# Reordering of the projection prologue in the fast path: PSUM banks for projections, early first energies, hand-over between images, and DMA queue for q

A Trainium2 kernel in Tile, reviewed for correctness before it was run.

## The reference

~~~python
import numpy as np
import jax
import jax.numpy as jnp
def _softmax(x, axis=-1):
    return jax.nn.softmax(x, axis=axis)
def _gelu(x):
    return jax.nn.gelu(x, approximate=True)
def _silu(x):
    return jax.nn.silu(x)
def _sigmoid(x):
    return jax.nn.sigmoid(x)
def _layernorm(x, axis=-1, eps=1e-5):
    m = jnp.mean(x, axis=axis, keepdims=True)
    v = jnp.var(x, axis=axis, keepdims=True)
    return (x - m) / jnp.sqrt(v + eps)
def _scatter_add(tgt, idx, src, axis=0):
    return tgt.at[idx].add(src)
def _segment_sum(src, seg, n):
    return jax.ops.segment_sum(src, seg, n)
kernel_name = 'mk_conv_seq_d1_conv_nhwc256_79adce'
def setup_inputs(seed: int = 0):
    np.random.seed(seed)
    _w = jnp.asarray
    def _rec_inputs():
        import jax
        import jax.numpy as jnp
        _gk = jax.random.key(seed)
        x = -0.0002928 + 1 * jax.random.normal(jax.random.fold_in(_gk, 1), (4, 64, 64, 256), jnp.float32)
        return x
    x = _rec_inputs()
    def _L0_conv_setup():
        import jax, jax.numpy as jnp
        import numpy as np
        key = jax.random.key(seed)
        ks = jax.random.split(key, 8)
        B, W, H, C = (4, 64, 64, 256)
        C2 = C // 2
        s = 0.05
        x = jax.random.normal(ks[0], (B, W, H, C), dtype=jnp.float32)
        Wq = jax.random.normal(ks[1], (C, C2), dtype=jnp.float32) * s
        bq = jax.random.normal(ks[2], (C2,), dtype=jnp.float32) * s
        Wk = jax.random.normal(ks[3], (C, C2), dtype=jnp.float32) * s
        bk = jax.random.normal(ks[4], (C2,), dtype=jnp.float32) * s
        Wv = jax.random.normal(ks[5], (C, C), dtype=jnp.float32) * s
        bv = jax.random.normal(ks[6], (C,), dtype=jnp.float32) * s
        gamma = jnp.array([0.5], dtype=jnp.float32)
        return {'x': x, 'Wq': Wq, 'bq': bq, 'Wk': Wk, 'bk': bk, 'Wv': Wv, 'bv': bv, 'gamma': gamma}
    _L0_conv_all = _L0_conv_setup()
    _L0_conv_in = {k: v for k, v in _L0_conv_all.items() if k in ('Wq', 'bq', 'Wk', 'bk', 'Wv', 'bv', 'gamma', )}
    del _L0_conv_all
    return {
        "x": x,
        "L0_conv_Wq": _L0_conv_in["Wq"],
        "L0_conv_bq": _L0_conv_in["bq"],
        "L0_conv_Wk": _L0_conv_in["Wk"],
        "L0_conv_bk": _L0_conv_in["bk"],
        "L0_conv_Wv": _L0_conv_in["Wv"],
        "L0_conv_bv": _L0_conv_in["bv"],
        "L0_conv_gamma": _L0_conv_in["gamma"],
    }
def reference(x, L0_conv_Wq, L0_conv_bq, L0_conv_Wk, L0_conv_bk, L0_conv_Wv, L0_conv_bv, L0_conv_gamma):
    import jax
    import jax.numpy as jnp
    def _L0_conv_ref(x, Wq, bq, Wk, bk, Wv, bv, gamma):
        import jax, jax.numpy as jnp
        import numpy as np
        B, W, H, C = x.shape
        N = W * H
        q = jnp.einsum('bwhc,cd->bwhd', x, Wq) + bq
        k = jnp.einsum('bwhc,cd->bwhd', x, Wk) + bk
        v = jnp.einsum('bwhc,cd->bwhd', x, Wv) + bv
        pq = q.reshape(B, -1, N)
        pk = k.reshape(B, -1, N)
        pv = v.reshape(B, -1, N)
        energy = jnp.einsum('bcn,bcm->bnm', pq, pk)
        attention = jax.nn.softmax(energy, axis=-1)
        out = jnp.einsum('bcm,bnm->bcn', pv, attention)
        out = out.reshape(B, W, H, C)
        return gamma * out + x
    def _gn(v, G=32, eps=1e-5):
        B_, H_, W_, C_ = v.shape
        g = v.reshape(B_, H_, W_, G, C_ // G)
        m = jnp.mean(g, axis=(1, 2, 4), keepdims=True)
        s = jnp.var(g, axis=(1, 2, 4), keepdims=True)
        return ((g - m) / jnp.sqrt(s + eps)).reshape(v.shape)
    def _ln_c(v, eps=1e-6):
        m = jnp.mean(v, axis=-1, keepdims=True)
        s = jnp.var(v, axis=-1, keepdims=True)
        return (v - m) / jnp.sqrt(s + eps)
    def _ln_t(v, eps=1e-5):
        m = jnp.mean(v, axis=-1, keepdims=True)
        s = jnp.var(v, axis=-1, keepdims=True)
        return (v - m) / jnp.sqrt(s + eps)
    def _to_tokens(v):
        B_, H_, W_, C_ = v.shape
        return v.reshape(B_, H_ * W_, C_)
    def _from_tokens(t, like):
        return t.reshape(like.shape)
    x = _L0_conv_ref(x, L0_conv_Wq, L0_conv_bq, L0_conv_Wk, L0_conv_bk, L0_conv_Wv, L0_conv_bv, L0_conv_gamma)
    return x
~~~

## The kernel before

This version passed the check below.

~~~python
from contextlib import ExitStack
from itertools import cycle
import concourse.bass as bass
import concourse.tile as tile
from concourse import mybir
from concourse.masks import make_identity
from concourse._compat import with_exitstack
F32 = mybir.dt.float32
F32R = mybir.dt.float32r
I32 = mybir.dt.int32
AF = mybir.ActivationFunctionType
ALU = mybir.AluOpType
AX = mybir.AxisListType
PSUM = bass.MemoryType.PSUM
DRAM = bass.MemoryType.DRAM
@with_exitstack
def kernel_body(
    ctx: ExitStack,
    tc: tile.TileContext,
    x: bass.AP,
    wq: bass.AP,
    bq: bass.AP,
    wk: bass.AP,
    bk: bass.AP,
    wv: bass.AP,
    bv: bass.AP,
    gamma: bass.AP,
    out: bass.AP,
):
    nc = tc.nc
    B, W, H, C = x.shape
    P = 128
    N = W * H
    C2 = C // 2
    NM = N // P
    KC = C // P
    NI = NM // 2
    Z_LOW, Z_HIGH = 2.0**-60, 2.0**80
    assert (C, C2, N, KC) == (256, P, 4096, 2)
    def columns(t, nb):
        return t.rearrange("b w h c -> b (w h c)").rearrange(
            "b (a s g f) -> b g a s f", a=P, s=2, f=nb
        )
    XB = 256
    xv, ov = columns(x, XB), columns(out, XB)
    const = ctx.enter_context(tc.tile_pool(name="const", bufs=1))
    def load_x(pool, b, g):
        t = pool.tile([P, 2, XB], F32, tag="x", name=f"x_{b}_{g}")
        nc.sync.dma_start(t, xv[b, g])
        return t
    ident = const.tile([P, P], F32, name="ident")
    make_identity(nc, ident)
    ones = const.tile([P, P], F32, name="ones")
    nc.vector.memset(ones, 1.0)
    wqk_sb = const.tile([P, KC, 2 * C2], F32, name="wqk_sb")
    nc.scalar.dma_start(wqk_sb[:, :, :C2], wq.rearrange("(k p) d -> p k d", p=P))
    nc.scalar.dma_start(wqk_sb[:, :, C2:], wk.rearrange("(k p) d -> p k d", p=P))
    wv_sb = const.tile([P, KC, C], F32, name="wv_sb")
    nc.scalar.dma_start(wv_sb, wv.rearrange("(k p) e -> p k e", p=P))
    bqk_sb = const.tile([P, 2 * C2], F32, name="bqk_sb")
    nc.scalar.dma_start(bqk_sb[:, :C2], bq.partition_broadcast(P))
    nc.scalar.dma_start(bqk_sb[:, C2:], bk.partition_broadcast(P))
    bv_sb = const.tile([P, KC], F32, name="bv_sb")
    for eh in range(KC):
        nc.scalar.dma_start(bv_sb[:, eh : eh + 1], bv[eh * P : (eh + 1) * P].unsqueeze(1))
    gam = const.tile([P, 1], F32, name="gam")
    nc.scalar.dma_start(gam, gamma.partition_broadcast(P))
    class Projection:
        def __init__(self, b, xpool, psum, xt_out, qk_out, v_out):
            self.b, self.xpool, self.psum = b, xpool, psum
            self.xt_out, self.qk_out, self.v_out = xt_out, qk_out, v_out
            self.xs, self.xt = {}, {}
        def load(self, g):
            if g < NI and g not in self.xs:
                self.xs[g] = load_x(self.xpool, self.b, g)
        def transposed(self, i):
            for g in range(i, i + 3):
                self.load(g)
            pool, tag = self.psum()
            tp = pool.tile([P, KC, 2, P], F32, tag=tag, name=f"xt_{self.b}_{i}")
            for k in range(KC):
                for s in range(2):
                    nc.tensor.transpose(
                        tp[:, k, s, :],
                        self.xs[i][:, s, k * P : (k + 1) * P],
                        ident,
                    )
            self.xt[i] = self.xt_out(i)
            nc.scalar.copy(self.xt[i], tp)
        def qk(self, i):
            pool, tag = self.psum()
            qk = pool.tile([P, 2, 2 * C2], F32, tag=tag, name=f"qk_{self.b}_{i}")
            for s in range(2):
                for k in range(KC):
                    nc.tensor.matmul(
                        qk[:, s, :],
                        self.xt[i][:, k, s, :],
                        wqk_sb[:, k, :],
                        start=(k == 0),
                        stop=(k == KC - 1),
                    )
            for dst, o in self.qk_out(i):
                w = dst.shape[2]
                nc.vector.tensor_tensor(
                    dst,
                    qk[:, :, o : o + w],
                    bqk_sb[:, o : o + w].unsqueeze(1).to_broadcast([P, 2, w]),
                    ALU.add,
                )
        def v(self, i):
            pool, tag = self.psum()
            vp = pool.tile([P, KC, C], F32, tag=tag, name=f"v_{self.b}_{i}")
            for eh in range(KC):
                for k in range(KC):
                    nc.tensor.matmul(
                        vp[:, eh, :],
                        wv_sb[:, k, eh * P : (eh + 1) * P],
                        self.xt[i][:, k].rearrange("p s a -> p (s a)"),
                        start=(k == 0),
                        stop=(k == KC - 1),
                    )
            to, bias, scale = self.v_out(i)
            for eh in range(KC):
                nc.scalar.activation(
                    to[:, eh, :],
                    vp[:, eh, :],
                    AF.Identity,
                    bias=bias[:, eh : eh + 1],
                    scale=scale,
                )
    NB = 256
    NJ = NB // P
    NG = N // NB
    NU = NM // 4
    STEPS = NG * NU
    LOOK = 3
    LAG = 1
    E = 2.0**-12
    UPPER = 1.0 - 2.0**-13
    again = const.tile([P, 1], I32, name="again")
    zall = const.tile([P, B * NG, NJ], F32, name="zall")
    bv4_sb = const.tile([P, KC], F32, name="bv4_sb")
    nc.scalar.mul(bv4_sb, bv_sb, 1.0 / E)
    with ExitStack() as fast:
        fast.enter_context(tc.manual_schedule())
        pool = lambda name, bufs, **kw: fast.enter_context(
            tc.tile_pool(name=name, bufs=bufs, **kw)
        )
        xpool, xtpool, qkv = pool("xpool", 3), pool("xtpool", LAG + 2), pool("qkv", 1)
        ppool, work, kpool = pool("ppool", 2), pool("work", 2), pool("kpool", 3)
        dram = pool("dram", 2, space=DRAM)
        ps_s = pool("ps_s", 2, space=PSUM)
        ps_o = pool("ps_o", 1, space=PSUM)
        ps_t = pool("ps_t", 1, space=PSUM)
        vh = qkv.tile([P, NM, C + 2], F32R, tag="vh", name="vh")
        vl = qkv.tile([P, NM, C + 2], F32R, tag="vl", name="vl")
        vd = qkv.tile([P, NM, C], F32R, tag="vd", name="vd")
        for t in (vh, vl):
            nc.vector.tensor_copy(t[:, :, C:], ones[:, : 2 * NM].rearrange("p (m t) -> p m t", t=2))
        images, qd, kf, units, loads, now = [], {}, {}, {}, {}, {}
        tags = cycle("ab")
        active = []
        def start(pieces):
            active.append(pieces)
            next(pieces)
        def proceed():
            for pieces in list(active):
                if next(pieces, StopIteration) is StopIteration:
                    active.remove(pieces)
        def image(b):
            def xt_out(i):
                return xtpool.tile([P, KC, 2, P], F32, tag="xt", name=f"xts_{b}_{i}")
            def qk_out(i):
                now["qk"] = work.tile([P, 2, 2 * C2], F32, tag="qk", name=f"qks_{b}_{i}")
                return ((now["qk"], 0),)
            def v_out(i):
                now["v4"] = work.tile([P, KC, C], F32, tag="v4", name=f"v4_{b}_{i}")
                return now["v4"], bv4_sb, 1.0 / E
            images.append(Projection(b, xpool, lambda: (ps_s, next(tags)), xt_out, qk_out, v_out))
            for g in range(NG):
                qd[b, g] = dram.tile([P, NJ, P], F32, tag=f"qd{g}", name=f"qd_{b}_{g}")
            for t in range(NU):
                kf[b, t] = dram.tile([P, 2, 2, 3 * P], F32R, tag=f"kf{t}", name=f"kf_{b}_{t}")
        def halved(f, x):
            h = f[:, :, 0, :]
            nc.scalar.activation(h, x, AF.Identity, scale=UPPER / 64)
            for j, s, op in ((1, -64.0, ALU.add), (2, 64.0 * (1.0 + E), ALU.subtract)):
                nc.vector.scalar_tensor_tensor(
                    f[:, :, j, :], h.bitcast(F32), s, x, ALU.mult, op
                )
        def project_qk(b, i):
            images[b].qk(i)
            x = now["qk"]
            for s in range(2):
                nc.sync.dma_start(qd[b, i // 2 + NG // 2 * s][:, i % 2, :], x[:, s, :C2])
            f = kpool.tile([P, 2, 3, P], F32R, tag="f", name=f"f_{b}_{i}", bufs=2)
            halved(f, x[:, :, C2:])
            nc.gpsimd.dma_start(kf[b, i // 2][:, i % 2], f.rearrange("p s j d -> p s (j d)"))
        def project_v(b, i):
            images[b].v(i)
            v4 = now["v4"]
            m = slice(2 * i, 2 * i + 2)
            h = vh[:, m, :C]
            nc.scalar.activation(h, v4, AF.Identity, scale=UPPER * E)
            for t, f in ((vl, 1.0 / E), (vd, 1.0 / E + 1.0)):
                nc.vector.scalar_tensor_tensor(
                    t[:, m, :C], h.bitcast(F32), -f, v4, ALU.mult, ALU.add
                )
        def load_q(b, g):
            t = work.tile([P, NJ, P], F32, tag="qr", name=f"qr_{b}_{g}")
            nc.sync.dma_start(t, qd[b, g])
            loads[b, "qr", g] = t
        def halve_q(b, g):
            t = work.tile([P, NJ, 3, P], F32R, tag="q", name=f"q_{b}_{g}")
            halved(t, loads.pop((b, "qr", g)))
            loads[b, "q", g] = t
        def load_k(b, u):
            if u < STEPS:
                t = kpool.tile([P, 4, 3, P], F32R, tag="k", name=f"k_{b}_{u}")
                nc.gpsimd.dma_start(t.rearrange("p (i s) f d -> p i s (f d)", s=2), kf[b, u % NU])
                loads[b, "k", u] = t
        def energy(b, u, k):
            g, t = divmod(u, NU)
            if k == 0:
                x = ppool.tile([P, 4, NB], F32, tag="x", name=f"x_{b}_{u}", bufs=3)
                y = ppool.tile([P, 4, NB], F32, tag="y", name=f"y_{b}_{u}")
                units[b, u] = x, y
            x, y = units[b, u]
            q, kt = loads[b, "q", g], loads[b, "k", u]
            sa = ps_s.tile([P, 2, NJ, P], F32, tag="a", name=f"sa_{b}_{u}_{k}")
            sb = ps_s.tile([P, 2, NJ, P], F32, tag="b", name=f"sb_{b}_{u}_{k}")
            for i in range(2):
                for to, f, first, last in ((sa, 0, True, False), (sa, 1, False, True), (sb, 2, True, True)):
                    nc.tensor.matmul(
                        to[:, i], kt[:, 2 * k + i, f, :], q[:, :, f, :], start=first, stop=last
                    )
            for to, sp, scale in ((x, sa, (1.0 + E) / E), (y, sb, -1.0 / E)):
                nc.scalar.activation(
                    to[:, 2 * k : 2 * k + 2, :],
                    sp.rearrange("p i j d -> p i (j d)"),
                    AF.Exp,
                    scale=scale,
                )
        def join(b, u):
            x, y = units[b, u]
            nc.vector.tensor_tensor(x, x, y, ALU.mult)
            units[b, u] = x
        def upper(b, u):
            h = ppool.tile([P, 4, NB], F32R, tag="h", name=f"h_{b}_{u}", bufs=3)
            nc.scalar.activation(h, units[b, u], AF.Identity, scale=UPPER)
            units[b, u] = units[b, u], h
        def halves(b, u):
            x, h = units[b, u]
            l = ppool.tile([P, 4, NB], F32R, tag="l", name=f"l_{b}_{u}")
            nc.vector.tensor_tensor(l, x, h.bitcast(F32), ALU.subtract)
            d = ppool.tile([P, 4, NB], F32R, tag="d", name=f"d_{b}_{u}")
            nc.vector.scalar_tensor_tensor(
                d, h.bitcast(F32), 1.0 + E, x, ALU.mult, ALU.subtract
            )
            units[b, u] = h, l, d
        def attend(b, u, j):
            g, t = divmod(u, NU)
            if t == j == 0:
                now["acc"] = [
                    ps_o.tile([P, C + 2], F32, tag=f"a{j}", name=f"a{j}_{b}_{g}")
                    for j in range(NJ)
                ]
                now["bb"] = ps_o.tile([P, NJ, C], F32, tag="bb", name=f"bb_{b}_{g}")
            h, l, d = units[b, u]
            a, bb = now["acc"][j], now["bb"]
            n = slice(j * P, (j + 1) * P)
            for out_, left, right in ((a, h, vh), (a, l, vl), (bb[:, j, :], d, vd)):
                for i in range(4):
                    m = 2 * t + i // 2 + NI * (i % 2)
                    nc.tensor.matmul(
                        out_,
                        left[:, i, n],
                        right[:, m, :],
                        start=(t == i == 0 and (left is h or left is d and j == 0)),
                        stop=(t == NU - 1 and i == 3 and left is not h),
                        skip_group_check=True,
                    )
            if t == NU - 1 and j == NJ - 1:
                now["o"] = work.tile([P, NJ, C], F32, tag="o", name=f"o_{b}_{g}")
                nc.scalar.copy(now["o"], bb)
        def whole(b, g):
            o = now["o"]
            for j in range(NJ):
                a = now["acc"][j]
                nc.vector.tensor_copy(zall[:, b * NG + g, j : j + 1], a[:, C : C + 1])
            for j in range(NJ):
                a = now["acc"][j]
                nc.vector.scalar_tensor_tensor(
                    o[:, j, :], a[:, :C], 1.0 + E, o[:, j, :], ALU.mult, ALU.add
                )
        def finish(b, g, o, xr):
            yield
            r = work.tile([P, NJ], F32, tag="r", name=f"r_{b}_{g}")
            nc.vector.reciprocal(r, zall[:, b * NG + g, :])
            nc.vector.tensor_tensor(r, r, gam.to_broadcast([P, NJ]), ALU.mult)
            for j in range(NJ):
                nc.scalar.activation(
                    o[:, j, :], o[:, j, :], AF.Identity, scale=r[:, j : j + 1]
                )
            yield
            yield
            tp = ps_t.tile([P, 2, NB], F32, tag="t", name=f"ot_{b}_{g}")
            for s in range(2):
                for j in range(NJ):
                    nc.tensor.transpose(
                        tp[:, s, j * P : (j + 1) * P], o[:, j, s * P : (s + 1) * P], ident
                    )
            yield
            nc.vector.tensor_tensor(xr, xr, tp, ALU.add)
            nc.gpsimd.dma_start(ov[b, g], xr)
        image(0)
        for b in range(B):
            pr = images[b]
            pr.transposed(0)
            for i in range(NI):
                if i + 1 < NI:
                    pr.transposed(i + 1)
                if i == NI - 1:
                    for k in range(2):
                        energy(b, 0, k)
                project_qk(b, i)
                if i == NI - 4:
                    load_q(b, 0)
                    load_k(b, 0)
                if i == NI - 3:
                    halve_q(b, 0)
                    load_k(b, 1)
                if i >= LAG:
                    project_v(b, i - LAG)
                proceed()
            load_k(b, 2)
            join(b, 0)
            upper(b, 0)
            for k in range(2):
                energy(b, 1, k)
            load_k(b, 3)
            for i in range(NI - LAG, NI):
                project_v(b, i)
            halves(b, 0)
            join(b, 1)
            upper(b, 1)
            for k in range(2):
                energy(b, 2, k)
            load_k(b, 4)
            for u in range(STEPS):
                g, t = divmod(u, NU)
                ahead = u + LOOK
                if ahead // NU + 1 < NG and ahead % NU == 3:
                    load_q(b, ahead // NU + 1)
                if u == STEPS - NU and b + 1 < B:
                    image(b + 1)
                if u >= STEPS - 2 and b + 1 < B:
                    images[b + 1].load(u - STEPS + 2)
                if t == NU - 3:
                    loads[b, "x", g] = load_x(xpool, b, g)
                for k in range(2):
                    if ahead < STEPS:
                        energy(b, ahead, k)
                    if k == 0 and u + 2 < STEPS:
                        join(b, u + 2)
                        upper(b, u + 2)
                load_k(b, ahead + 2)
                proceed()
                if u + 1 < STEPS:
                    halves(b, u + 1)
                if ahead // NU + 1 < NG and ahead % NU == 5:
                    halve_q(b, ahead // NU + 1)
                for j in range(NJ):
                    attend(b, u, j)
                if t == NU - 1:
                    whole(b, g)
                    start(finish(b, g, now["o"], loads.pop((b, "x", g))))
                proceed()
        while active:
            proceed()
    zs = const.tile([P, 1], F32, name="zs")
    zf = zall.rearrange("p n j -> p (n j)")
    ok = const.tile([P, B * NG * NJ], F32, name="ok")
    nc.vector.tensor_scalar(ok, zf, Z_LOW, None, ALU.is_ge)
    nc.vector.scalar_tensor_tensor(ok, zf, Z_HIGH, ok, ALU.is_le, ALU.mult)
    nc.vector.tensor_reduce(zs, ok, AX.X, ALU.min)
    nc.vector.tensor_scalar(zs, zs, 0.5, None, ALU.is_lt)
    with tc.tile_pool(name="ps_z", bufs=1, space=PSUM) as ps_z:
        zp = ps_z.tile([P, 1], F32, name="zp")
        nc.tensor.matmul(zp, ones, zs, start=True, stop=True)
        nc.vector.tensor_copy(again, zp)
    NB = 512
    NG = N // NB
    NJ = NB // P
    NP = NM // 2
    xg, og = columns(x, NB), columns(out, NB)
    with tc.If(nc.values_load(again[0:1, 0:1]) > 0), ExitStack() as general:
        pool = lambda name, bufs, **kw: general.enter_context(
            tc.tile_pool(name=name, bufs=bufs, **kw)
        )
        xpool, xtpool, qkv = pool("gx", 2), pool("gxt", 2), pool("gqkv", 1)
        ppool, work = pool("gp", NP + 2), pool("gw", 1)
        ps_s = pool("gs", 2, space=PSUM)
        ps_t = pool("gt", 2, space=PSUM)
        ps_o = pool("go", 1, space=PSUM)
        for b in range(B):
            pvT = qkv.tile([P, NM, C], F32, tag="pvT", name=f"gpvT_{b}")
            pq = qkv.tile([P, NM, P], F32, tag="pq", name=f"gpq_{b}")
            pk = qkv.tile([P, NM, P], F32, tag="pk", name=f"gpk_{b}")
            pqf = pq.rearrange("p j d -> p (j d)")
            pr = Projection(
                b,
                xpool,
                lambda: (ps_t, "t"),
                lambda i: xtpool.tile([P, KC, 2, P], F32, tag="xt", name=f"gxt_{b}_{i}"),
                lambda i: ((pq[:, i::NI, :], 0), (pk[:, i::NI, :], C2)),
                lambda i: (pvT[:, 2 * i : 2 * i + 2, :], bv_sb, 1.0),
            )
            for i in range(NI):
                pr.transposed(i)
                pr.qk(i)
                pr.v(i)
            for g in range(NG):
                ps = []
                mx = work.tile([P, 2, NB], F32, tag="mx", name=f"gmx_{b}_{g}")
                for t in range(NP):
                    sp = ps_s.tile([P, 2, NB], F32, tag="s", name=f"gs_{b}_{g}_{t}")
                    for h in range(2):
                        nc.tensor.matmul(
                            sp[:, h, :],
                            pk[:, 2 * t + h, :],
                            pqf[:, g * NB : (g + 1) * NB],
                            start=True,
                            stop=True,
                        )
                    p = ppool.tile([P, 2, NB], F32, tag="p", name=f"gp_{b}_{g}_{t}")
                    nc.scalar.copy(p, sp)
                    ps.append(p)
                    nc.vector.tensor_tensor(mx, mx if t else p, p, ALU.max)
                m1 = work.tile([P, NB], F32, tag="m1", name=f"gm1_{b}_{g}")
                nc.vector.tensor_tensor(m1, mx[:, 0, :], mx[:, 1, :], ALU.max)
                tp = ps_t.tile([P, NJ, P], F32, tag="t", name=f"gmt_{b}_{g}")
                for j in range(NJ):
                    nc.tensor.transpose(tp[:, j, :], m1[:, j * P : (j + 1) * P], ident)
                cm = work.tile([P, NJ], F32, tag="cm", name=f"gcm_{b}_{g}")
                nc.vector.tensor_reduce(cm, tp, AX.X, ALU.max)
                diag = work.tile([P, NJ, P], F32, tag="diag", name=f"gdiag_{b}_{g}")
                nc.vector.tensor_tensor(
                    diag,
                    ident.unsqueeze(1).to_broadcast([P, NJ, P]),
                    cm.unsqueeze(2).to_broadcast([P, NJ, P]),
                    ALU.mult,
                )
                sb = ps_t.tile([P, NB], F32, tag="t", name=f"gsb_{b}_{g}")
                nc.tensor.matmul(
                    sb, ones, diag.rearrange("p j n -> p (j n)"), start=True, stop=True
                )
                shift = work.tile([P, NB], F32, tag="shift", name=f"gshift_{b}_{g}")
                nc.vector.tensor_copy(shift, sb)
                ssum = work.tile([P, 2, NB], F32, tag="ssum", name=f"gssum_{b}_{g}")
                acc = [
                    ps_o.tile([P, NB], F32, tag=f"o{s}", name=f"go{s}_{b}_{g}")
                    for s in range(2)
                ]
                for t, p in enumerate(ps):
                    nc.vector.tensor_tensor(
                        p, p, shift.unsqueeze(1).to_broadcast([P, 2, NB]), ALU.subtract
                    )
                    nc.scalar.activation(p, p, AF.Exp)
                    if t == 0:
                        nc.vector.tensor_copy(ssum, p)
                    else:
                        nc.vector.tensor_tensor(ssum, ssum, p, ALU.add)
                    for h in range(2):
                        for s in range(2):
                            nc.tensor.matmul(
                                acc[s],
                                pvT[:, 2 * t + h, s * P : (s + 1) * P],
                                p[:, h, :],
                                start=(t == h == 0),
                                stop=(2 * t + h == NM - 1),
                            )
                xr = xpool.tile([P, 2, NB], F32, tag="xr", name=f"gxr_{b}_{g}")
                nc.sync.dma_start(xr, xg[b, g])
                nc.vector.tensor_tensor(ssum[:, 0, :], ssum[:, 0, :], ssum[:, 1, :], ALU.add)
                zb = ps_t.tile([P, NB], F32, tag="t", name=f"gzb_{b}_{g}")
                nc.tensor.matmul(zb, ones, ssum[:, 0, :], start=True, stop=True)
                r = work.tile([P, NB], F32, tag="r", name=f"gr_{b}_{g}")
                nc.vector.reciprocal(r, zb)
                for s in range(2):
                    y = work.tile([P, NB], F32, tag="y", name=f"gy_{b}_{g}_{s}")
                    nc.vector.scalar_tensor_tensor(y, r, gam, acc[s], ALU.mult, ALU.mult)
                    nc.vector.tensor_tensor(xr[:, s, :], xr[:, s, :], y, ALU.add)
                nc.sync.dma_start(og[b, g], xr)
_INS = [
    "x", "L0_conv_Wq", "L0_conv_bq", "L0_conv_Wk", "L0_conv_bk",
    "L0_conv_Wv", "L0_conv_bv", "L0_conv_gamma",
]
_OUT = (4, 64, 64, 256)
def kernel(**inputs):
    import numpy as _np
    import concourse.bacc as _bacc
    from concourse.bass_utils import run_bass_kernel_spmd as _run
    nc = _bacc.Bacc("TRN2", target_bir_lowering=False, num_devices=1)
    arrays, args = {}, []
    for name in _INS:
        a = _np.ascontiguousarray(inputs[name])
        arrays[f"in_{name}_dram"] = a
        args.append(
            nc.dram_tensor(
                f"in_{name}_dram", a.shape, mybir.dt.from_np(a.dtype), kind="ExternalInput"
            ).ap()
        )
    args.append(nc.dram_tensor("out_0_dram", _OUT, F32, kind="ExternalOutput").ap())
    with tile.TileContext(nc) as tc:
        kernel_body(tc, *args)
    r = _run(nc, [arrays], core_ids=[0])
    return r.results[0]["out_0_dram"]
~~~

## The change

The change overlaps each image's projection with the start of its attention and with the tail of the image before. From trip 3 the projections rotate through the output and transpose banks, which attention is not yet using. This leaves the `ps_s` banks free for the first three energy units, which `begin` spreads over trips 8 to 15. The next image's first transposes and first q/k projection move to the end of the current image, and the q spill moves to the GpSimd DMA queue.

~~~diff
--- before.py
+++ after.py
@@ -73,9 +73,9 @@
         def load(self, g):
             if g < NI and g not in self.xs:
                 self.xs[g] = load_x(self.xpool, self.b, g)
         def transposed(self, i):
-            for g in range(i, i + 3):
+            for g in range(i, i + 2):
                 self.load(g)
             pool, tag = self.psum()
             tp = pool.tile([P, KC, 2, P], F32, tag=tag, name=f"xt_{self.b}_{i}")
             for k in range(KC):
@@ -133,9 +133,8 @@
     NG = N // NB
     NU = NM // 4
     STEPS = NG * NU
     LOOK = 3
-    LAG = 1
     E = 2.0**-12
     UPPER = 1.0 - 2.0**-13
     again = const.tile([P, 1], I32, name="again")
     zall = const.tile([P, B * NG, NJ], F32, name="zall")
@@ -145,9 +144,9 @@
         fast.enter_context(tc.manual_schedule())
         pool = lambda name, bufs, **kw: fast.enter_context(
             tc.tile_pool(name=name, bufs=bufs, **kw)
         )
-        xpool, xtpool, qkv = pool("xpool", 3), pool("xtpool", LAG + 2), pool("qkv", 1)
+        xpool, xtpool, qkv = pool("xpool", 3), pool("xtpool", 3), pool("qkv", 1)
         ppool, work, kpool = pool("ppool", 2), pool("work", 2), pool("kpool", 3)
         dram = pool("dram", 2, space=DRAM)
         ps_s = pool("ps_s", 2, space=PSUM)
         ps_o = pool("ps_o", 1, space=PSUM)
@@ -157,9 +156,10 @@
         vd = qkv.tile([P, NM, C], F32R, tag="vd", name="vd")
         for t in (vh, vl):
             nc.vector.tensor_copy(t[:, :, C:], ones[:, : 2 * NM].rearrange("p (m t) -> p m t", t=2))
         images, qd, kf, units, loads, now = [], {}, {}, {}, {}, {}
-        tags = cycle("ab")
+        energies = cycle((ps_s, tag) for tag in "ab")
+        outputs = cycle([(ps_o, "a0"), (ps_o, "a1"), (ps_o, "bb"), (ps_t, "t")])
         active = []
         def start(pieces):
             active.append(pieces)
             next(pieces)
@@ -175,9 +175,9 @@
                 return ((now["qk"], 0),)
             def v_out(i):
                 now["v4"] = work.tile([P, KC, C], F32, tag="v4", name=f"v4_{b}_{i}")
                 return now["v4"], bv4_sb, 1.0 / E
-            images.append(Projection(b, xpool, lambda: (ps_s, next(tags)), xt_out, qk_out, v_out))
+            images.append(Projection(b, xpool, lambda: next(now["banks"]), xt_out, qk_out, v_out))
             for g in range(NG):
                 qd[b, g] = dram.tile([P, NJ, P], F32, tag=f"qd{g}", name=f"qd_{b}_{g}")
             for t in range(NU):
                 kf[b, t] = dram.tile([P, 2, 2, 3 * P], F32R, tag=f"kf{t}", name=f"kf_{b}_{t}")
@@ -191,9 +191,9 @@
         def project_qk(b, i):
             images[b].qk(i)
             x = now["qk"]
             for s in range(2):
-                nc.sync.dma_start(qd[b, i // 2 + NG // 2 * s][:, i % 2, :], x[:, s, :C2])
+                nc.gpsimd.dma_start(qd[b, i // 2 + NG // 2 * s][:, i % 2, :], x[:, s, :C2])
             f = kpool.tile([P, 2, 3, P], F32R, tag="f", name=f"f_{b}_{i}", bufs=2)
             halved(f, x[:, :, C2:])
             nc.gpsimd.dma_start(kf[b, i // 2][:, i % 2], f.rearrange("p s j d -> p s (j d)"))
         def project_v(b, i):
@@ -312,51 +312,54 @@
                     )
             yield
             nc.vector.tensor_tensor(xr, xr, tp, ALU.add)
             nc.gpsimd.dma_start(ov[b, g], xr)
+        def begin(b, i):
+            if i == 8:
+                load_q(b, 0)
+            if i == 9:
+                halve_q(b, 0)
+            if 8 <= i <= 10:
+                load_k(b, i - 8)
+            if i >= 10:
+                energy(b, (i - 10) // 2, i % 2)
+            if i in (12, 14):
+                join(b, i // 2 - 6)
+            if i in (13, 15):
+                upper(b, i // 2 - 6)
+                load_k(b, i // 2 - 3)
         image(0)
         for b in range(B):
             pr = images[b]
-            pr.transposed(0)
-            for i in range(NI):
+            if b == 0:
+                now["banks"] = energies
+                pr.transposed(0)
+                pr.transposed(1)
+                project_qk(b, 0)
+            for i in range(1, NI):
+                if i == 3:
+                    now["banks"] = outputs
                 if i + 1 < NI:
                     pr.transposed(i + 1)
-                if i == NI - 1:
-                    for k in range(2):
-                        energy(b, 0, k)
+                begin(b, i)
                 project_qk(b, i)
-                if i == NI - 4:
-                    load_q(b, 0)
-                    load_k(b, 0)
-                if i == NI - 3:
-                    halve_q(b, 0)
-                    load_k(b, 1)
-                if i >= LAG:
-                    project_v(b, i - LAG)
+                project_v(b, i - 1)
                 proceed()
-            load_k(b, 2)
-            join(b, 0)
-            upper(b, 0)
-            for k in range(2):
-                energy(b, 1, k)
-            load_k(b, 3)
-            for i in range(NI - LAG, NI):
-                project_v(b, i)
             halves(b, 0)
-            join(b, 1)
-            upper(b, 1)
-            for k in range(2):
-                energy(b, 2, k)
-            load_k(b, 4)
+            project_v(b, NI - 1)
             for u in range(STEPS):
                 g, t = divmod(u, NU)
                 ahead = u + LOOK
                 if ahead // NU + 1 < NG and ahead % NU == 3:
                     load_q(b, ahead // NU + 1)
                 if u == STEPS - NU and b + 1 < B:
                     image(b + 1)
-                if u >= STEPS - 2 and b + 1 < B:
-                    images[b + 1].load(u - STEPS + 2)
+                if u >= STEPS - 3 and b + 1 < B:
+                    now["banks"] = energies
+                    if u == STEPS - 3:
+                        images[b + 1].load(0)
+                    elif u == STEPS - 2:
+                        images[b + 1].transposed(0)
                 if t == NU - 3:
                     loads[b, "x", g] = load_x(xpool, b, g)
                 for k in range(2):
                     if ahead < STEPS:
@@ -375,10 +378,13 @@
                 if t == NU - 1:
                     whole(b, g)
                     start(finish(b, g, now["o"], loads.pop((b, "x", g))))
                 proceed()
-        while active:
-            proceed()
+            if b + 1 < B:
+                images[b + 1].transposed(1)
+                project_qk(b + 1, 0)
+            while active:
+                proceed()
     zs = const.tile([P, 1], F32, name="zs")
     zf = zall.rearrange("p n j -> p (n j)")
     ok = const.tile([P, B * NG * NJ], F32, name="ok")
     nc.vector.tensor_scalar(ok, zf, Z_LOW, None, ALU.is_ge)
~~~

## The check

The check is the build for the chip, then a run in the instruction-level simulator with its race detector on. The run must end, and the outputs must be finite and agree with the reference within bounds. The ways it can end:

A. it passes
B. a data race: two accesses to the same memory (SBUF, PSUM or DRAM) that nothing orders, a PSUM bank conflict among them
C. a semaphore race: a wait that different increments can meet, or an increment or clear that is not ordered with a wait and can change what the wait sees
D. deadlock or hang: instructions wait on each other for ever, whether the build finds the cycle, the simulator stops, or the run times out
E. NaN or inf turns up in an output or on the way
F. wrong values: finite, but they differ from the reference by more than the check allows
G. a read of memory that was never written or still holds another tile's data, or an access out of bounds
H. the build refuses the kernel: no space, an operand or instruction that the hardware rules do not allow, or a check of the builder such as low-precision accumulation
I. the chip stops the program with an error

## The review, before the run

Constants: NI = 16, NU = 8, NG = 16, STEPS = 128, NJ = 2.

**PSUM budget.** `ps_s` has two tags of two bufs, `ps_o` has three tags and `ps_t` has one, so eight banks as before. Tag `a0` now holds both a [P, 258] and a 2 KiB tile. A slot is sized to the largest tile and padded to one bank, so nothing grows.

**Bank hand-over, the place deserving least trust.** `outputs` serves trips 3 to 15 plus `project_v(b, NI - 1)`, 39 tiles per image, so the rotation starts on a different bank each image.
- Every such tile is evacuated by its own `copy`, `tensor_tensor` or `activation` before the fourth tile after it.
- The last is evacuated before `attend(b, 0, 0)` first writes `a0` and `bb`.
- In the other direction, `whole(b, 15)` and the copy of `bb` are in step 127. The `t` bank's last user, `finish(b, 15)`, is drained by `while active` before trip 3 of the next image.
- `ps_s` is used by projections only from step 126 to trip 2. The last energy is issued at step 124 and the next at trip 10.

**Written-bits.** Projection matmuls leave bits set in `a0`, `a1` and `bb`. The first `h` matmul has `start` and clears its whole bank. For `bb` the j = 0 `d` matmul clears the bank, so the j = 1 first matmul overwrites. This matches the Trainium skill's PSUM page on zero regions. All attention groups reach `stop` at t = 7, and `qk` and `v` meet no open group.

**`begin` schedule.**
- Energy gets (u, k) = (0,0), (0,1), (1,0), (1,1), (2,0), (2,1) at i = 10 to 15.
- Joins 0 and 1 fall at 12 and 14, uppers 0 and 1 at 13 and 15, and `halves(b, 0)` after the loop. The steady loop starts in the same state as before.
- `load_k` 0 to 4 falls at 8, 9, 10, 13 and 15. `kf[b, t]` is written at i = 2t and 2t + 1, so all are already written (t = 4: written at 8 and 9, read at 15).
- `qd[b, 0]` is written at i = 0 and 1, and loaded at 8.

**Slots in code order.**
- `k` (3): k3 at i = 13 follows energy 0, which ends at 11. k4 at 15 follows energy 1, which ends at 13. k5 at step 0 follows energy 2.
- `y` (2): y2 at i = 14 follows join 0 at 12. y3 follows join 1.
- ppool `x` (3): x3 at step 0 follows `halves(b, 0)`.
- `h` (3): h3 at step 1 follows `attend(b, 0, *)`.
- `xt` (3): `xt[i+1]` reuses `xt[i-2]`, last read by `project_v(b, i-2)` in the preceding trip.
- xpool `x` (3): xs0 and x_b_15 are loaded at step 125, xs1 at 126. xs2 comes after the loop, when xs0 has been transposed. xs3 at trip 1 comes after `finish` released x_b_15. `range(i, i + 2)` keeps this within three. No release lies after the allocation that needs it.
- DRAM tags: image b + 1 writes `qd` and `kf` tiles of its own. Image b's last `kf` read is issued at step 122.

**Coverage of the projections.** For b = 0, `transposed` 0 and 1 and `project_qk` 0 run before the loop. Otherwise they run at step 126 and after it. Trips 1 to 15 do `transposed` 2 to 15, `project_qk` 1 to 15 and `project_v` 0 to 14, then 15. Each index runs once.

**Shared v buffers.** `vh`, `vl` and `vd` are single. `project_v(b + 1, 0)` comes at trip 1, after every `attend` of image b, and Tile orders the write after the reads.

**q spill on GpSimd.** F32 to F32 with no cast. The tile dependency orders it before `load_q` on the sync queue.

**Python details.** `energies` is a lazy generator over `ps_s`, but `cycle` has cached both items before `ps_s` is rebound. No use of `LAG` or `tags` remains. The general path shares `transposed`; loading two tiles suits its `gx` pool of two.

**Numerics.** No arithmetic, shape or scale changes, and no tile is read before its writer.

A 90%, B 2%, C 1%, D 3%, E 0.5%, F 1%, G 1%, H 1%, I 0.5%.

Forecast: A.

## The result

The version passed the check. It also gave the right result on a Trainium2 chip.

## An earlier try

An earlier version of this change deadlocked:

~~~text
DeadlockException: Deadlock detected!
Tile xt_1_4_8316 (needed by I-8317, InstMatmult from kernel.py::83) is waiting for a slot of tag 't' of pool 'ps_t' (bufs=1); all of that tag's slots are held by ot_0_15_8309.
If the tiles on a line above must be live at the same time, raise bufs= for their tag or give some of them another tag.
  line 521, in kernel: with tile.TileContext(nc) as tc:
~~~

From that version to this one:

~~~diff
--- before.py
+++ after.py
@@ -192,7 +192,7 @@
             images[b].qk(i)
             x = now["qk"]
             for s in range(2):
-                nc.sync.dma_start(qd[b, i // 2 + NG // 2 * s][:, i % 2, :], x[:, s, :C2])
+                nc.gpsimd.dma_start(qd[b, i // 2 + NG // 2 * s][:, i % 2, :], x[:, s, :C2])
             f = kpool.tile([P, 2, 3, P], F32R, tag="f", name=f"f_{b}_{i}", bufs=2)
             halved(f, x[:, :, C2:])
             nc.gpsimd.dma_start(kf[b, i // 2][:, i % 2], f.rearrange("p s j d -> p s (j d)"))
@@ -359,9 +359,6 @@
                         images[b + 1].load(0)
                     elif u == STEPS - 2:
                         images[b + 1].transposed(0)
-                    else:
-                        images[b + 1].transposed(1)
-                        project_qk(b + 1, 0)
                 if t == NU - 3:
                     loads[b, "x", g] = load_x(xpool, b, g)
                 for k in range(2):
@@ -382,8 +379,11 @@
                     whole(b, g)
                     start(finish(b, g, now["o"], loads.pop((b, "x", g))))
                 proceed()
-        while active:
-            proceed()
+            if b + 1 < B:
+                images[b + 1].transposed(1)
+                project_qk(b + 1, 0)
+            while active:
+                proceed()
     zs = const.tile([P, 1], F32, name="zs")
     zf = zall.rearrange("p n j -> p (n j)")
     ok = const.tile([P, B * NG * NJ], F32, name="ok")
~~~

## Which parts matter

Each of these was run through the same check:

- the change without its part at lines 77 to 77 (from `for g in range(i, i + 3):`) of the kernel before: passed the check
- the change without its part at lines 137 to 149 (from `LAG = 1`) of the kernel before: passed the check
- the change without its part at lines 195 to 195 (from `nc.sync.dma_start(qd[b, i // 2 + NG // 2 * s][:, i % 2, :], x[:, s, :C`) of the kernel before: passed the check

## Why

**PSUM bank `t` between two images.** This is the decisive place. `outputs` cycles through `a0`, `a1`, `bb` and `t`. Image 0 draws 39 tiles from it: 12 transposes and 13 q/k projections in trips 3 to 15, 13 v projections in the same trips, and the final `project_v(b, NI - 1)`. Since 39 mod 4 is 3, image 1's first draw, `transposed(4)` in trip 3, lands on `t`.

`finish(b, 15)` also uses `t`. `start` takes it to its first `yield`, and the `proceed()` that ends step 127 takes it to its second. The next two resumptions pass a bare `yield` and then write `ot`. The one after that emits the reader, `nc.vector.tensor_tensor(xr, xr, tp, ALU.add)`.

In the earlier try those resumptions fell at the ends of trips 1, 2 and 3 of image 1. The code order was therefore:
1. the write of `ot_0_15` at the end of trip 2;
2. the transposes into `xt_1_4` at the start of trip 3;
3. the add that reads `ot_0_15` at the end of trip 3.

The waiter is `xt_1_4`, on TensorE. The holder is `ot_0_15`, which is written before the waiter but last read after it. The add also stands behind VectorE's bias add of `project_qk(b, 3)`. That add needs matmuls which follow the blocked transposes on TensorE. This closes the cycle if each engine keeps its code order, and the exception names exactly these two tiles.

The present version drains `finish` before the next image's loop with `while active:` inside `for b`, so the add precedes every draw of the next image from `outputs`. By count, images 2 and 3 would have met the same fault in their own trip 3, on the second and third draw; not run.

The move of `transposed(1)` and `project_qk(b + 1, 0)` out of step 127 came in the same revision. The two were not run apart. The count points to the drain, since those two calls draw from `energies`.

**What the left-out parts say.**
- Putting the q spill back on `nc.sync` passed, so the pass does not need the queue change.
- Restoring `LAG` gives the same pool size of three, so it decides nothing.
- Restoring `range(i, i + 3)` passed too. At step 126 it asks for a fourth `xpool` slot while the three are held by input tiles 0 and 1 of the next image and by `x_b_15`. The release, the transposes of tile 0, comes later in the code. The likely reason it passes is that the wait sits on the sync DMA queue, while the transposes run on TensorE and need only tile 0. Here the late release does not depend on the waiter.

**The other banks.** `whole(b, g)` and `nc.scalar.copy(now["o"], bb)` read `a0`, `a1` and `bb` within step 127, before the next image's first draw from `outputs`. In the other direction each projection tile is evacuated in the function that writes it, so nothing is left unread when `attend(b, 0, 0)` starts.

**Accumulation bits.** Projections leave bits set in these banks. The first `h` matmul of each `j` and the first j = 0 `d` matmul carry `start`; the latter clears the bank for the j = 1 half of `bb` as well, per the zero-region rule of the Trainium skill's PSUM page. Without that flag the first sums could add onto projection data.

**The early energies.** `load_k(b, 3)` at trip 13 follows the last use of tile 0 at trip 11. `load_k(b, 4)` at 15 follows the last use of tile 1 at 13. The DRAM halves they read were written in trips 2t and 2t + 1.

**Not settled.** No run shows whether the general path was taken, or how much time the overlap saves.

## On a chip

The simulator pass leaves open how the chip behaves with PSUM bits inherited from an earlier kernel, which the skill's PSUM page says persist; by the code, each accumulation's first matmul carries `start`, except the j = 1 half of `bb`, whose bank the first j = 0 `d` matmul has cleared. The chip run shown gave the right result, but nothing shown says which branch it took or how fast it ran.

## The review in hindsight

The forecast was right. The deciding step was "The `t` bank's last user, `finish(b, 15)`, is drained by `while active` before trip 3 of the next image". The earlier try deadlocked on exactly that pair of tiles when the drain was not there. The review also counted 39 tiles per image and saw that the starting bank shifts, which is why image 1 begins on `t`.

One step is right, but the pass did not need it: "`range(i, i + 2)` keeps this within three. No release lies after the allocation that needs it." The run with `range(i, i + 3)` restored passed, although there an allocation at step 126 does precede the release it needs. Code order of release and allocation is a stricter test than that run needed. A further check is whether the releasing instruction depends, through engine queues or data, on the one that waits.

## What to carry to other kernels

When a PSUM tag is lent to a second phase, find the last reader of the first phase's tile, including one emitted later by a deferred generator, and place it in code order against the second phase's first write. Count draws from a rotating set of banks over whole outer trips, since a remainder shifts which bank is hit first. Where an allocation precedes the release it needs in the code, ask whether that release waits, through engine queues or data, on the blocked instruction: the compute-side case here deadlocked, and the DMA prefetch case passed.
